# A change to a kernel

A Trainium2 kernel in raw Bass. Each change is traced through the code before it is run; then its result is given, and at the end why.

## The reference

~~~python
import numpy as np
import jax
import jax.numpy as jnp
def _softmax(x, axis=-1):
    return jax.nn.softmax(x, axis=axis)
def _gelu(x):
    return jax.nn.gelu(x, approximate=True)
def _silu(x):
    return jax.nn.silu(x)
def _sigmoid(x):
    return jax.nn.sigmoid(x)
def _layernorm(x, axis=-1, eps=1e-05):
    m = jnp.mean(x, axis=axis, keepdims=True)
    v = jnp.var(x, axis=axis, keepdims=True)
    return (x - m) / jnp.sqrt(v + eps)
def _scatter_add(tgt, idx, src, axis=0):
    return tgt.at[idx].add(src)
def _segment_sum(src, seg, n):
    return jax.ops.segment_sum(src, seg, n)
kernel_name = 'mk_adaln_ffn_d1_seqx_r4_f74301'
def setup_inputs(seed: int=0):
    np.random.seed(seed)
    _w = jnp.asarray
    def _rec_inputs():
        import jax
        import jax.numpy as jnp
        _rk = jax.random.key(seed)
        x = -1.394e-06 + 0.9999 * jax.random.normal(jax.random.fold_in(_rk, 1), (16, 256, 512), jnp.float32)
        _lenS = 256 - jax.random.randint(jax.random.fold_in(_rk, 7), (16,), 0, max(1, 256 // 4) + 1, jnp.int32)
        _lenS2 = 256 - jax.random.randint(jax.random.fold_in(_rk, 8), (16,), 0, max(1, 256 // 4) + 1, jnp.int32)
        cond_2048 = -0.00499425 + 1.0058 * jax.random.normal(jax.random.fold_in(_rk, 11), (16, 512), jnp.float32)
        return (x, cond_2048)
    x, cond_2048 = _rec_inputs()
    def _L0_cond_setup():
        import jax, jax.numpy as jnp
        import numpy as np
        B, T, D = (16, 128, 512)
        key = jax.random.key(seed)
        k0, k1, k2, k3 = jax.random.split(key, 4)
        scale = 1.0 / np.sqrt(D)
        return {'initial_state': jax.random.normal(k0, (B, D), jnp.float32), 'inputs': jax.random.normal(k1, (B, T, D), jnp.float32), 'W_ih': jax.random.normal(k2, (D, 3 * D), jnp.float32) * scale, 'W_hh': jax.random.normal(k3, (D, 3 * D), jnp.float32) * scale, 'b_ih': jnp.zeros((3 * D,), jnp.float32), 'b_hh': jnp.zeros((3 * D,), jnp.float32)}
    _L0_cond_all = _L0_cond_setup()
    _L0_cond_in = {k: v for k, v in _L0_cond_all.items() if k in ('W_ih', 'W_hh', 'b_ih', 'b_hh')}
    del _L0_cond_all
    def _L0_ffn_setup():
        import jax, jax.numpy as jnp
        import numpy as np
        IN_F, OUT_F = (512, 512)
        N_EXPERTS, RANK, TOP_K = (8, 128, 2)
        key = jax.random.key(seed)
        k_x, k_r, k_a, k_b = jax.random.split(key, 4)
        hidden_states = jax.random.normal(k_x, (4, 1024, IN_F), dtype=jnp.float32)
        router_w = jax.random.normal(k_r, (IN_F, N_EXPERTS), dtype=jnp.float32) * IN_F ** (-0.5)
        Wa = jax.random.normal(k_a, (N_EXPERTS, IN_F, RANK), dtype=jnp.float32) * IN_F ** (-0.5)
        Wb = jax.random.normal(k_b, (N_EXPERTS, RANK, OUT_F), dtype=jnp.float32) * RANK ** (-0.5)
        return {'hidden_states': hidden_states, 'router_w': router_w, 'Wa': Wa, 'Wb': Wb}
    _L0_ffn_all = _L0_ffn_setup()
    _L0_ffn_in = {k: v for k, v in _L0_ffn_all.items() if k in ('router_w', 'Wa', 'Wb')}
    del _L0_ffn_all
    return {'x': x, 'cond_2048': cond_2048, 'L0_cond_W_ih': _L0_cond_in['W_ih'], 'L0_cond_W_hh': _L0_cond_in['W_hh'], 'L0_cond_b_ih': _L0_cond_in['b_ih'], 'L0_cond_b_hh': _L0_cond_in['b_hh'], 'L0_ffn_router_w': _L0_ffn_in['router_w'], 'L0_ffn_Wa': _L0_ffn_in['Wa'], 'L0_ffn_Wb': _L0_ffn_in['Wb']}
def reference(x, cond_2048, L0_cond_W_ih, L0_cond_W_hh, L0_cond_b_ih, L0_cond_b_hh, L0_ffn_router_w, L0_ffn_Wa, L0_ffn_Wb):
    import jax
    import jax.numpy as jnp
    def _L0_cond_ref(initial_state, inputs, W_ih, W_hh, b_ih, b_hh):
        import jax, jax.numpy as jnp
        import numpy as np
        B, T, D = (16, 128, 512)
        def cell(h, x):
            gi = x @ W_ih + b_ih
            gh = h @ W_hh + b_hh
            i_r, i_z, i_n = jnp.split(gi, 3, axis=-1)
            h_r, h_z, h_n = jnp.split(gh, 3, axis=-1)
            r = jax.nn.sigmoid(i_r + h_r)
            z = jax.nn.sigmoid(i_z + h_z)
            n = jnp.tanh(i_n + r * h_n)
            h_new = (1.0 - z) * n + z * h
            return (h_new, h_new)
        xs = jnp.swapaxes(inputs, 0, 1)
        _, hs = jax.lax.scan(cell, initial_state, xs)
        return jnp.swapaxes(hs, 0, 1)
    def _L0_ffn_ref(hidden_states, router_w, Wa, Wb):
        import jax, jax.numpy as jnp
        import numpy as np
        IN_F, OUT_F = (512, 512)
        N_EXPERTS, RANK, TOP_K = (8, 128, 2)
        B, S, D = hidden_states.shape
        x = hidden_states.reshape(-1, D)
        norm = jnp.maximum(jnp.linalg.norm(x, axis=-1, keepdims=True), 1e-12)
        router_logits = x / norm @ router_w
        routing_weights = jax.nn.softmax(router_logits.astype(jnp.float32), axis=-1)
        rw, selected_experts = jax.lax.top_k(routing_weights, TOP_K)
        rw = rw / jnp.sum(rw, axis=-1, keepdims=True)
        rw = rw.astype(hidden_states.dtype)
        combine = jnp.sum(jax.nn.one_hot(selected_experts, N_EXPERTS, dtype=rw.dtype) * rw[..., None], axis=1)
        out = jnp.zeros((x.shape[0], OUT_F), dtype=hidden_states.dtype)
        for e in range(N_EXPERTS):
            out = out + combine[:, e, None] * (x @ Wa[e] @ Wb[e])
        return out.reshape(B, S, OUT_F)
    x = x + _L0_ffn_ref(_L0_cond_ref(cond_2048, x, L0_cond_W_ih, L0_cond_W_hh, L0_cond_b_ih, L0_cond_b_hh), L0_ffn_router_w, L0_ffn_Wa, L0_ffn_Wb)
    return x
_drawn_inputs = setup_inputs
def setup_inputs(seed=0):
    import zlib
    import numpy as np
    out = dict(_drawn_inputs(seed))
    spreads = {'L0_cond_b_ih': (0.0, 0.1), 'L0_cond_b_hh': (0.0, 0.1)}
    factors = {}
    for name, (base, spread) in spreads.items():
        noise = np.random.default_rng([zlib.crc32(name.encode()), seed]).standard_normal(out[name].shape)
        drawn = base * np.exp(spread * noise) if base else spread * noise
        out[name] = jnp.asarray(drawn.astype(out[name].dtype))
    for name, factor in factors.items():
        out[name] = (out[name] * factor).astype(out[name].dtype)
    return out
~~~

## The kernel

This version passes the check below. Parts that the changes do not touch are left out, as marked.

~~~python
from contextlib import ExitStack
import concourse.bass as bass
from concourse import mybir
F32 = mybir.dt.float32
F16 = mybir.dt.float16
BF16 = mybir.dt.bfloat16
U32 = mybir.dt.uint32
ALU = mybir.AluOpType
ACT = mybir.ActivationFunctionType
P = 128
PART_SCALE = 128.0
PROD_SCALE = PART_SCALE * PART_SCALE
TERMS = ((0, 0), (0, 1), (1, 0))
NORM_FLOOR = 1e-12
def wait(eng, sem, value):
    if isinstance(value, int) and value <= 0:
        return
    eng.wait_ge(sem, value)
def gru_moe_kernel(nc, x, cond, W_ih, W_hh, b_ih, b_hh, router_w, Wa, Wb, out):
    B, T, D = x.shape
    NE, _, R = Wa.shape
    K = D // P
    S = P // B
    NB = T // S
    G = 3 * P
# ... lines 26 to 29 left out
    with ExitStack() as ctx:
        def sb(name, shape, dt=F32):
            return ctx.enter_context(nc.sbuf_tensor(name, shape, dt))
        def ps(name, shape):
            return ctx.enter_context(nc.psum_tensor(name, shape, F32))
        def sem(name):
            return ctx.enter_context(nc.semaphore(name))
# ... lines 37 to 49 left out
        bias_hh = sb("bias_hh", [P, 2, D])
        bias_in = sb("bias_in", [P, 3, D])
        bias_hn = sb("bias_hn", [P, P])
        ident = sb("ident", [P, P], F16)
        ones = sb("ones", [P, 1])
        half_pow = sb("half_pow", [P, 1])
        expert_no = sb("expert_no", [P, NE])
        cond_sb = sb("cond_sb", [P, P])
        cond_t = sb("cond_t", [P, K, 32])
        xin = sb("xin", [P, S // 2, P])
        xt = sb("xt", [P, K, S // 2, 32])
        xp = sb("xp", [P, 2, K, P], F16)
        gi_n = sb("gi_n", [P, D])
        gi_t = sb("gi_t", [P, D])
        gi_p = sb("gi_p", [P, K, 2, 2, P], F16)
        seed = sb("seed", [P, 2, S // 2, G], F16)
        in_nat = sb("in_nat", [P, S // 2, P])
        st = sb("st", [P, 2, 2, K, 32], F16)
        hist = sb("hist", [P, K, S, B])
        rr = sb("rr", [P, P])
        zz = sb("zz", [P, P])
        omz = sb("omz", [P, P])
        rhn = sb("rhn", [P, P])
        npre = sb("npre", [P, P])
# ... lines 74 to 99 left out
        gates = [ps(f"gates{i}", [P, 4 * P]) for i in range(2)]
# ... lines 101 to 103 left out
        gibank = ps("gibank", [P, 4 * P])
# ... lines 105 to 112 left out
        bias_step = sem("bias_step")
        xin_loaded = sem("xin_loaded")
# ... lines 115 to 119 left out
        gi_biased = sem("gi_biased")
        gi_hi_ready = sem("gi_hi_ready")
        gi_lo_ready = sem("gi_lo_ready")
        seed_placed = [sem(f"seed{r}_placed") for r in range(4)]
        in_placed = [sem(f"in{r}_placed") for r in range(4)]
        seeds_done = sem("seeds_done")
        gates_done = sem("gates_done")
        r_ready = sem("r_ready")
        z_ready = sem("z_ready")
        omz_ready = sem("omz_ready")
        rhn_ready = sem("rhn_ready")
        npre_ready = sem("npre_ready")
# ... lines 132 to 157 left out
        N_CONST = 6
        SQ_STEPS, TOP_STEPS, RN_STEPS, COMB_STEPS = 3, 5, 2, 4
        N_XIN = 16 * 2 * K
        N_PLACE = 16 * K
        SPLITS = []
        def split_ih(k):
            for g in range(3):
                SPLITS.append((wih_loaded[k], 16, wih32[:, k, g, :, :].rearrange("p j c -> p (j c)"),
                               [wih[:, p, k, g, :] for p in range(2)]))
        def split_hh(k):
            for g in range(3):
                SPLITS.append((whh_loaded[k], 16, whh32[:, k, g, :, :],
                               [whh[:, p, k, :, g * P:(g + 1) * P] for p in range(2)]))
# ... lines 171 to 175 left out
        N_GRU_SPLITS = len(SPLITS)
        STATE_AT, X_AFTER, BIAS_AT = N_GRU_SPLITS - 8, N_GRU_SPLITS - 6, N_GRU_SPLITS - 3
# ... lines 178 to 182 left out
        LATE_SPLITS = [[N_GRU_SPLITS + n for n in ns] for ns in ([], [0], [1], [2], [3, 4], [5, 6], [7, 8], [])]
        PER_GATE = K * len(TERMS)
        GI_GATES = (2, 0, 1)
        GI_WORK = ((1, 6, 12), (1, 12, 16), (1, 16, 20), (1, 20, 24), (1, 24, 30), (1, 30, 36), (2, 0, 2), (2, 2, 6))
        SEED_WORK = {0: 1, 3: 2, 5: 3, 7: 4}
        block = ctx.enter_context(nc.Block())
        @block.sync
        def _(sp):
            def load_x(blk, n):
                wait(sp, x_turned, n)
                for j in range(K):
                    for q in range(2):
                        p0 = 32 * j + B * q
                        sp.dma_start(xin[p0:p0 + B, :, :], x_parts[blk, j, q]).then_inc(xin_loaded, 16)
            def load_residual(f):
                wait(sp, acc_done, f * NE)
                sp.dma_start(xres[:, :], x_blocks[f]).then_inc(xres_loaded, 16)
            def store(f):
                wait(sp, acc_done, (f + 1) * NE)
                sp.dma_start(out_blocks[f], outb[:, :]).then_inc(out_sent, 16)
            ih_rows = W_ih.rearrange("(j k c) n -> k j c n", j=K, k=K)
            def load_ih(k):
                sp.dma_start(wih32[:, k, :, :, :].rearrange("p g j c -> p (g j c)"), ih_rows[k]
                             ).then_inc(wih_loaded[k], 16)
# ... lines 207 to 223 left out
                sp.dma_start(rw32[:, k, :], router_w.rearrange("(j k c) e -> k j c e", j=K, k=K)[k]
                             ).then_inc(rw_loaded, 16)
            load_x(1, 1)
            def place_n(b, r):
                if isinstance(b, int) and b == 0:
                    wait(sp, gi_biased, 1)
                else:
                    wait(sp, npre_ready, (b - 1) * S + 2 * r + 2)
                for j in range(K):
                    sp.dma_start(in_nat[32 * j:32 * j + 32, r, :], gi_n[32 * r:32 * r + 32, j * P:(j + 1) * P]
                                 ).then_inc(in_placed[r], 16)
            def place_seed(b, r):
                if r == 0:
                    wait(sp, gi_lo_ready, 2 * (b + 1))
                else:
                    wait(sp, seeds_done, (b - 1) * (S // 2) + r + 1)
                for j in range(K):
                    sp.dma_start(seed[32 * j:32 * j + 32, :, r, 0:2 * P],
                                 gi_p[32 * r:32 * r + 32, j, :, :, :].rearrange("p t g c -> p t (g c)")
                                 ).then_inc(seed_placed[r], 16)
            for r in range(4):
                place_n(0, r)
            for r in range(4):
                place_seed(0, r)
            load_x(2, 2)
            wait(sp, weights_split, N_GRU_SPLITS)
            sp.dma_start(wb32, Wb.rearrange("e r n -> r e n")).then_inc(wb_loaded, 16)
            for k in range(K):
                for j in range(K):
                    d0 = j * P + k * 32
                    sp.dma_start(wa32[32 * j:32 * j + 32, k, :, :],
                                 Wa[:, d0:d0 + 32, :].rearrange("e p r -> p e r")).then_inc(wa_loaded, 16)
            def block_of(i, later, ffn=True):
                if ffn:
                    load_residual(i - 1)
                for r in range(2):
                    place_n(i + 1, r)
                for r in range(4):
                    place_seed(i + 1, r)
                for r in range(2, 4):
                    place_n(i + 1, r)
                load_x(later, i + 3)
                if ffn:
                    store(i - 1)
            block_of(0, 3, ffn=False)
            with sp.Fori(1, NB - 3) as i:
                block_of(i, i + 3)
            for i in range(NB - 3, NB):
                block_of(i, 0)
            load_residual(NB - 1)
            store(NB - 1)
            wait(sp, out_sent, 16 * NB)
            for r in range(4):
                wait(sp, in_placed[r], N_PLACE * (NB + 1))
                wait(sp, seed_placed[r], N_PLACE * (NB + 1))
            wait(sp, xin_loaded, N_XIN * (NB + 3))
        @block.gpsimd
        def _(pool):
            nc.gpsimd.memset(cond_sb[:, :], 0.0).then_inc(consts_ready, 1)
            nc.gpsimd.memset(st[:, :, :, :, :], 0.0).then_inc(consts_ready, 1)
            nc.gpsimd.memset(ident[:, :], 0.0).then_inc(consts_ready, 1)
            nc.gpsimd.memset(ones[:, :], 1.0).then_inc(consts_ready, 1)
            nc.gpsimd.memset(half_pow[:, :], 0.5).then_inc(consts_ready, 1)
            pool.wait_ge(consts_ready, 3)
            nc.gpsimd.affine_select(out=ident[:, :], in_=ident[:, :], compare_op=ALU.not_equal, fill=PART_SCALE,
                                    base=0, pattern=[[-1, P]], channel_multiplier=1).then_inc(consts_ready, 1)
            nc.gpsimd.iota(expert_no[:, :], pattern=[[1, NE]], base=0, channel_multiplier=0,
                           allow_small_or_imprecise_dtypes=True).then_inc(consts_ready, 1)
            def square(f):
                wait(pool, h_ready, (f + 1) * S + 1)
                h = hist[:, :, :, :].rearrange("p k s b -> p (k s b)")
                nc.gpsimd.tensor_tensor(sq[:, :], h, h, ALU.mult).then_inc(sq_step, 1)
                wait(pool, sq_step, f * SQ_STEPS + 1)
                nc.gpsimd.tensor_tensor(sq2[:, :], sq[:, 0:2 * P], sq[:, 2 * P:4 * P], ALU.add).then_inc(sq_step, 1)
                wait(pool, sq_step, f * SQ_STEPS + 2)
                wait(pool, ssum_done, f)
                nc.gpsimd.tensor_tensor(sqs[:, :], sq2[:, 0:P], sq2[:, P:2 * P], ALU.add).then_inc(sq_step, 1)
            def root(f):
                wait(pool, router_read, 2 * (f + 1))
                nc.gpsimd.tensor_tensor(norm[:, :], ssum[:, :], half_pow[:, :], ALU.pow).then_inc(norm_ready, 1)
            with pool.Fori(1, NB + 1) as i:
                square(i - 1)
                root(i - 1)
        @block.scalar
        def _(act):
# ... lines 309 to 311 left out
            def split_x(n):
                wait(act, x_turned, n + 1)
                wait(act, gi_done, 3 * n)
                nc.scalar.activation(xp[:, 0, :, :].rearrange("p k c -> p (k c)"),
                                     xt[:, :, :, :].rearrange("p k r c -> p (k r c)"), ACT.Copy,
                                     scale=PART_SCALE).then_inc(xhi_ready, 1)
            def gru_step(n, s):
                g = gates[s // 2 % 2]
                wait(act, gates_done, n + 1)
                nc.scalar.activation(rr[:, :], g[:, 0:P], ACT.Sigmoid, scale=1 / PROD_SCALE).then_inc(r_ready, 1)
                wait(act, rhn_ready, n + 1)
                nc.scalar.activation(zz[:, :], g[:, P:2 * P], ACT.Sigmoid, scale=1 / PROD_SCALE).then_inc(z_ready, 1)
                nc.scalar.activation(omz[:, :], g[:, P:2 * P], ACT.Sigmoid, scale=-1 / PROD_SCALE
                                     ).then_inc(omz_ready, 1)
                wait(act, npre_ready, n + 1)
                nc.scalar.activation(nn[:, :], npre[:, :], ACT.Tanh, scale=1 / PROD_SCALE).then_inc(n_ready, 1)
            def split_gates(b, c):
                wait(act, gi_biased, 3 * b + c + 1)
                for r in range(4):
                    wait(act, seed_placed[r], N_PLACE * b)
                nc.scalar.activation(gi_p[:, :, 0, c - 1, :], gi_t[:, :].rearrange("p (j c) -> p j c", c=P), ACT.Copy,
                                     scale=1 / PART_SCALE).then_inc(gi_hi_ready, 1)
            def split_states(f):
                wait(act, h_ready, (f + 1) * S + 1)
                wait(act, y_done, f * NE)
                nc.scalar.activation(hf[:, 0, :, :], hist[:, :, :, :].rearrange("p k s b -> p k (s b)"),
                                     ACT.Copy).then_inc(hfhi_ready, 1)
            def split_y(m, e):
                wait(act, y_done, m + 1)
                wait(act, o_done, m - 1 if e else m)
                nc.scalar.activation(y[:, e % 2, 0, :], ybank[e % 2][:, 0:P], ACT.Copy,
                                     scale=1 / PART_SCALE).then_inc(yhi_ready, 1)
            def weigh(f):
                wait(act, rnorm_step, (f + 1) * RN_STEPS)
                wait(act, top_step, (f + 1) * TOP_STEPS)
                nc.scalar.activation(wt[:, :], gap[:, :], ACT.Sigmoid, scale=rnorm[:, :]).then_inc(wt_ready, 1)
            def block_of(i, gru=True, ffn=True):
                for s in range(S):
                    if s == 0 and ffn:
                        split_states(i - 1)
                    if gru:
                        gru_step(i * S + s, s)
                        if s == 3:
                            split_gates(i + 1, 1)
                        if s == 5:
                            split_gates(i + 1, 2)
                            split_x(i + 2)
                    if not ffn:
                        for n in LATE_SPLITS[s]:
                            split_weights(n)
                    if ffn:
                        if s <= 6:
                            split_y((i - 1) * NE + s, s)
                        if s == 1:
                            weigh(i - 1)
                        if s == 6:
                            split_y((i - 1) * NE + 7, 7)
            def split_weights(n):
                loaded, count, src, (hi, _) = SPLITS[n]
                wait(act, loaded, count)
                nc.scalar.activation(hi, src, ACT.Copy, scale=PART_SCALE).then_inc(hi_split, 1)
            for n in range(N_GRU_SPLITS):
                split_weights(n)
                if n == X_AFTER:
                    split_x(0)
            split_gates(0, 1)
            split_gates(0, 2)
            split_x(1)
            block_of(0, ffn=False)
            with act.Fori(1, NB) as i:
                block_of(i)
            block_of(NB, gru=False)
        @block.vector
        def _(dve):
            def turn_x(n):
                wait(dve, xin_loaded, N_XIN * (n + 1))
                wait(dve, xhi_ready, n)
                wait(dve, xlo_ready, n)
                nc.vector.transpose(xt[:, :, :, :].rearrange("p k r c -> p r k c"),
                                    xin[:, :, :].rearrange("p r (k c) -> p r k c", c=32)).then_inc(x_turned, 1)
            def split_x(n):
                wait(dve, xhi_ready, n + 1)
                nc.vector.scalar_tensor_tensor(out=xp[:, 1, :, :].rearrange("p k c -> p (k c)"),
                                               in0=xt[:, :, :, :].rearrange("p k r c -> p (k r c)"),
                                               scalar=PART_SCALE, in1=xp[:, 0, :, :].rearrange("p k c -> p (k c)"),
                                               op0=ALU.mult, op1=ALU.subtract).then_inc(xlo_ready, 1)
            def bias_gate(b, c):
                wait(dve, gi_done, 3 * b + c + 1)
                if c == 0:
                    for r in range(4):
                        wait(dve, in_placed[r], N_PLACE * b)
                else:
                    wait(dve, gi_lo_ready, 2 * b + c - 1)
                nc.vector.tensor_tensor(gi_t[:, :] if c else gi_n[:, :], gibank[:, :], bias_in[:, GI_GATES[c], :],
                                        ALU.add).then_inc(gi_biased, 1)
            def split_gates(b, c):
                wait(dve, gi_hi_ready, 2 * b + c)
                nc.vector.scalar_tensor_tensor(out=gi_p[:, :, 1, c - 1, :],
                                               in0=gi_t[:, :].rearrange("p (j c) -> p j c", c=P),
                                               scalar=1 / PART_SCALE, in1=gi_p[:, :, 0, c - 1, :],
                                               op0=ALU.mult, op1=ALU.subtract).then_inc(gi_lo_ready, 1)
            def gru_step(n, s, i, ffn):
                g = gates[s // 2 % 2]
                q, q1 = s % 2, (s + 1) % 2
                if q == 0:
                    wait(dve, in_placed[s // 2], N_PLACE * (i + 1))
                wait(dve, r_ready, n + 1)
                nc.vector.tensor_tensor(rhn[:, :], rr[:, :], g[:, 2 * P:3 * P], ALU.mult).then_inc(rhn_ready, 1)
                wait(dve, rhn_ready, n + 1)
                nc.vector.tensor_tensor(npre[:, :], rhn[:, :], in_nat[:, s // 2, :], ALU.add).then_inc(npre_ready, 1)
                wait(dve, z_ready, n + 1)
                nc.vector.transpose(zt[:, :, :].rearrange("p k c -> p (k c)"), zz[:, :]).then_inc(z_turned, 1)
                wait(dve, n_ready, n + 1)
                nc.vector.scalar_tensor_tensor(out=u[:, :], in0=omz[:, :], scalar=PART_SCALE, in1=nn[:, :],
                                               op0=ALU.mult, op1=ALU.mult).then_inc(u_ready, 1)
                wait(dve, z_turned, n + 1)
                nc.vector.tensor_tensor(v[:, :, :], zt[:, :, B * q:B * q + B], hist[:, :, (s - 1) % S, :],
                                        ALU.mult).then_inc(v_ready, 1)
                wait(dve, u_ready, n + 1)
                nc.vector.transpose(ut[:, :, :].rearrange("p k c -> p (k c)"), u[:, :]).then_inc(u_turned, 1)
                wait(dve, u_turned, n + 1)
                uTq = ut[:, :, B * q:B * q + B]
                nc.vector.tensor_tensor(st[:, q1, 0, :, B * q1:B * q1 + B], uTq, v[:, :, :],
                                        ALU.add).then_inc(hhi_ready, 1)
                if s == 0 and ffn:
                    wait(dve, hfhi_ready, i)
                    wait(dve, hflo_ready, i)
                    wait(dve, sq_step, (i - 1) * SQ_STEPS + 1)
                nc.vector.tensor_tensor(hist[:, :, s, :], uTq, v[:, :, :], ALU.add).then_inc(h_ready, 1)
                wait(dve, h_ready, n + 2)
                nc.vector.tensor_tensor(st[:, q1, 1, :, B * q1:B * q1 + B], hist[:, :, s, :],
                                        st[:, q1, 0, :, B * q1:B * q1 + B], ALU.subtract).then_inc(hlo_ready, 1)
            def split_states(f):
                wait(dve, hfhi_ready, f + 1)
                nc.vector.tensor_tensor(hf[:, 1, :, :], hist[:, :, :, :].rearrange("p k s b -> p k (s b)"),
                                        hf[:, 0, :, :], ALU.subtract).then_inc(hflo_ready, 1)
# ... lines 448 to 484 left out
            def add_expert(f, e):
# ... lines 486 to 494 left out
                nc.vector.scalar_tensor_tensor(out=(outb if e == NE - 1 else acc)[:, :], in0=bank[:, :],
                                               scalar=comb[:, e:e + 1], in1=(xres if e == 0 else acc)[:, :],
                                               op0=ALU.mult, op1=ALU.add).then_inc(acc_done, 1)
            def block_of(i, gru=True, ffn=True):
                f = i - 1
                for s in range(S):
                    if s == 0 and ffn:
                        split_states(f)
                    if gru:
                        gru_step(i * S + s, s, i, ffn)
                        if s == 0:
                            bias_gate(i + 1, 0)
                        if s == 3:
                            bias_gate(i + 1, 1)
                            split_gates(i + 1, 1)
                        if s == 4:
                            turn_x(i + 2)
                        if s == 5:
                            bias_gate(i + 1, 2)
                            split_gates(i + 1, 2)
                            split_x(i + 2)
                    if not ffn:
                        for n in LATE_SPLITS[s]:
                            split_weights(n)
                    if ffn:
                        if s <= 6:
                            split_y(f * NE + s, s)
                        if s == 6:
                            split_y(f * NE + 7, 7)
                        if s == 0:
                            rank_experts(f)
                        if s == 1:
                            invert_norm(f)
                            combine(f)
                        if s >= 1:
                            add_expert(f, s - 1)
                        if s == 7:
                            add_expert(f, 7)
            def prepare_biases():
                dve.wait_ge(bias_loaded, 16 * 6)
                nc.vector.tensor_tensor(bias_ih[:, 0:2, :], bias_ih[:, 0:2, :], bias_hh[:, :, :], ALU.add
                                        ).then_inc(bias_step, 1)
                for r in range(4):
                    nc.vector.tensor_scalar(seed[:, 0, r, 2 * P:3 * P], bias_hn[:, :], PART_SCALE, None, ALU.mult
                                            ).then_inc(bias_step, 1)
                dve.wait_ge(bias_step, 5)
                nc.vector.tensor_scalar(bias_in[:, :, :], bias_ih[:, :, :], PROD_SCALE, None, ALU.mult
                                        ).then_inc(bias_step, 1)
                for r in range(4):
                    nc.vector.scalar_tensor_tensor(out=seed[:, 1, r, 2 * P:3 * P], in0=bias_hn[:, :],
                                                   scalar=PART_SCALE, in1=seed[:, 0, r, 2 * P:3 * P],
                                                   op0=ALU.mult, op1=ALU.subtract).then_inc(bias_step, 1)
            def prepare_state():
                dve.wait_ge(cond_loaded, 16 * K)
                nc.vector.transpose(cond_t[:, :, :].rearrange("p k c -> p (k c)"), cond_sb[:, :]).then_inc(cond_turned, 1)
                dve.wait_ge(cond_turned, 1)
                nc.vector.tensor_scalar(hist[:, :, S - 1, :], cond_t[:, :, 0:B], PART_SCALE, None, ALU.mult
                                        ).then_inc(h_ready, 1)
                dve.wait_ge(h_ready, 1)
                dve.wait_ge(consts_ready, 2)
                nc.vector.tensor_copy(st[:, 0, 0, :, 0:B], hist[:, :, S - 1, :]).then_inc(hhi_ready, 1)
                dve.wait_ge(hhi_ready, 1)
                nc.vector.tensor_tensor(st[:, 0, 1, :, 0:B], hist[:, :, S - 1, :], st[:, 0, 0, :, 0:B],
                                        ALU.subtract).then_inc(hlo_ready, 1)
            def split_weights(n):
                _, _, src, (hi, lo) = SPLITS[n]
                wait(dve, hi_split, n + 1)
                nc.vector.scalar_tensor_tensor(out=lo, in0=src, scalar=PART_SCALE, in1=hi, op0=ALU.mult,
                                               op1=ALU.subtract).then_inc(weights_split, 1)
            for n in range(N_GRU_SPLITS):
                if n == BIAS_AT:
# ... lines 566 to 570 left out
                    turn_x(0)
                if n == X_AFTER:
                    split_x(0)
            dve.wait_ge(bias_step, 10)
            for c in range(3):
                bias_gate(0, c)
                if c:
                    split_gates(0, c)
            turn_x(1)
            split_x(1)
            block_of(0, ffn=False)
# ... lines 582 to 585 left out
        def _(pe):
            def inputs_part(b, m0, m1):
                for m in range(m0, m1):
                    c, k, t = m // PER_GATE, m % PER_GATE // len(TERMS), m % len(TERMS)
                    ph, pw = TERMS[t]
                    if m == 0:
                        wait(pe, xhi_ready, b + 1)
                        wait(pe, xlo_ready, b + 1)
                    if m % PER_GATE == 0:
                        wait(pe, gi_biased, 3 * b + c)
                    mm = nc.tensor.matmul(gibank[:, :], xp[:, ph, k, :], wih[:, pw, k, GI_GATES[c], :],
                                          start=(m % PER_GATE == 0), stop=((m + 1) % PER_GATE == 0))
                    if (m + 1) % PER_GATE == 0:
                        mm.then_inc(gi_done, 1)
            def start_pair(b, r):
                wait(pe, seed_placed[r], N_PLACE * (b + 1))
                for part in range(2):
                    mm = nc.tensor.matmul(gates[r % 2][:, 0:G], ident[:, :], seed[:, part, r, :], start=(part == 0),
                                          stop=False, skip_group_check=True)
                mm.then_inc(seeds_done, 1)
            def state_part(n, s):
                g = gates[s // 2 % 2]
                for ph, pw in TERMS:
                    if pw == 0:
                        wait(pe, (hhi_ready, hlo_ready)[ph], n + 1)
                    for k in range(K):
                        for j in range(K):
                            mm = nc.tensor.matmul(g[32 * j:32 * j + 32, 0:G], st[:, s % 2, ph, k, :],
                                                  whh[:, pw, k, j, :], start=False, stop=True,
                                                  skip_group_check=True)
                mm.then_inc(gates_done, 1)
            def logits(f):
                wait(pe, hfhi_ready, f + 1)
                wait(pe, hflo_ready, f + 1)
                wait(pe, router_read, 2 * f)
                n = 0
                for k in range(K):
                    for ph, pw in TERMS:
                        mm = nc.tensor.matmul(rbank[:, 0:NE], hf[:, ph, k, :], rw[:, pw, k, :], start=(n == 0),
                                              stop=(n == 3 * K - 1), skip_group_check=True)
                        n += 1
                mm.then_inc(logits_done, 1)
            def sum_squares(f):
                wait(pe, sq_step, (f + 1) * SQ_STEPS)
                nc.tensor.matmul(rbank[:, NE:NE + 1], sqs[:, :], ones[:, :], start=False, stop=True,
                                 skip_group_check=True).then_inc(ssum_done, 1)
            def expert_down(f, e):
                m = f * NE + e
                wait(pe, ylo_ready, m - 1 if e else m)
                n = 0
                for k in range(K):
                    for ph, pw in TERMS:
                        mm = nc.tensor.matmul(ybank[e % 2][:, 0:P], wa[:, pw, k, e, :], hf[:, ph, k, :],
                                              start=(n == 0), stop=(n == 3 * K - 1))
                        n += 1
                mm.then_inc(y_done, 1)
            def expert_up(f, e):
                m = f * NE + e
                bank = obank[e % 2]
                wait(pe, ylo_ready, m + 1)
                wait(pe, acc_done, m - 1 if e else m)
                for n, (ph, pw) in enumerate(TERMS):
                    mm = nc.tensor.matmul(bank[:, :], y[:, e % 2, ph, :], wb[:, pw, e, :], start=(n == 0),
                                          stop=(n == 2))
                mm.then_inc(o_done, 1)
            def block_of(i, gru=True, ffn=True):
                f = i - 1
                for s in range(S):
                    n = i * S + s
                    if gru:
                        state_part(n, s)
                    if gru:
                        ahead, m0, m1 = GI_WORK[s]
                        inputs_part(i + ahead, 0 if s == 0 and not ffn else m0, m1)
                    if ffn:
                        if s == 0:
                            logits(f)
                        if s <= 6:
                            expert_down(f, s)
                        if s == 6:
                            expert_down(f, 7)
                        if s == 7:
                            expert_up(f, 6)
                    if gru and s in SEED_WORK:
                        start_pair(i + SEED_WORK[s] // 4, SEED_WORK[s] % 4)
                    if ffn:
                        if s == 0:
                            sum_squares(f)
                        if 1 <= s <= 6:
                            expert_up(f, s - 1)
                        if s == 7:
                            expert_up(f, 7)
            pe.wait_ge(consts_ready, N_CONST + 1)
            pe.wait_ge(weights_split, N_GRU_SPLITS)
            inputs_part(0, 0, 3 * PER_GATE)
            pe.wait_ge(bias_step, 10)
            start_pair(0, 0)
            block_of(0, ffn=False)
            pe.wait_ge(weights_split, len(SPLITS))
            with pe.Fori(1, NB) as i:
                block_of(i)
            block_of(NB, gru=False)
_INS = ['x', 'cond_2048', 'L0_cond_W_ih', 'L0_cond_W_hh', 'L0_cond_b_ih', 'L0_cond_b_hh', 'L0_ffn_router_w',
        'L0_ffn_Wa', 'L0_ffn_Wb']
def kernel(**inputs):
# ... lines 691 to 695 left out
    for name in _INS:
        a = np.ascontiguousarray(inputs[name])
        arrays[f"in_{name}"] = a
        args.append(nc.dram_tensor(f"in_{name}", a.shape, mybir.dt.from_np(a.dtype), kind="ExternalInput").ap())
    shape = inputs['x'].shape
    args.append(nc.dram_tensor("out_0", shape, F32, kind="ExternalOutput").ap())
# ... lines 702 to 704 left out
~~~

## The check

Each version is built for the chip and then run in the instruction-level simulator with its race detector on. The run must end, and the outputs must be finite and agree with the reference within bounds. A version can fail by a data race, a semaphore race, a deadlock, NaN or inf, wrong values, a read of memory that it has not written, or a refusal by the build. The simulator fills memory that was never written with NaN and refuses most reads of bytes that still belong to an earlier tile.

## Change 1, to the kernel above

~~~diff
--- before.py
+++ after.py
@@ -50,6 +50,7 @@
         bias_hh = sb("bias_hh", [P, 2, D])
         bias_in = sb("bias_in", [P, 3, D])
         bias_hn = sb("bias_hn", [P, P])
+        hn_p = sb("hn_p", [P, 2, P], F16)
         ident = sb("ident", [P, P], F16)
         ones = sb("ones", [P, 1])
         half_pow = sb("half_pow", [P, 1])
@@ -59,11 +60,9 @@
         xin = sb("xin", [P, S // 2, P])
         xt = sb("xt", [P, K, S // 2, 32])
         xp = sb("xp", [P, 2, K, P], F16)
-        gi_n = sb("gi_n", [P, D])
-        gi_t = sb("gi_t", [P, D])
-        gi_p = sb("gi_p", [P, K, 2, 2, P], F16)
-        seed = sb("seed", [P, 2, S // 2, G], F16)
-        in_nat = sb("in_nat", [P, S // 2, P])
+        gi32 = sb("gi32", [P, 3, D])
+        gi_p = sb("gi_p", [P, 2, K, 3, P], F16)
+        in_nat = sb("in_nat", [P, 2, P])
         st = sb("st", [P, 2, 2, K, 32], F16)
         hist = sb("hist", [P, K, S, B])
         rr = sb("rr", [P, P])
@@ -120,9 +119,8 @@
         gi_biased = sem("gi_biased")
         gi_hi_ready = sem("gi_hi_ready")
         gi_lo_ready = sem("gi_lo_ready")
-        seed_placed = [sem(f"seed{r}_placed") for r in range(4)]
-        in_placed = [sem(f"in{r}_placed") for r in range(4)]
         seeds_done = sem("seeds_done")
+        in_copied = sem("in_copied")
         gates_done = sem("gates_done")
         r_ready = sem("r_ready")
         z_ready = sem("z_ready")
@@ -158,7 +156,6 @@
         N_CONST = 6
         SQ_STEPS, TOP_STEPS, RN_STEPS, COMB_STEPS = 3, 5, 2, 4
         N_XIN = 16 * 2 * K
-        N_PLACE = 16 * K
         SPLITS = []
         def split_ih(k):
             for g in range(3):
@@ -183,8 +180,11 @@
         LATE_SPLITS = [[N_GRU_SPLITS + n for n in ns] for ns in ([], [0], [1], [2], [3, 4], [5, 6], [7, 8], [])]
         PER_GATE = K * len(TERMS)
         GI_GATES = (2, 0, 1)
-        GI_WORK = ((1, 6, 12), (1, 12, 16), (1, 16, 20), (1, 20, 24), (1, 24, 30), (1, 30, 36), (2, 0, 2), (2, 2, 6))
-        SEED_WORK = {0: 1, 3: 2, 5: 3, 7: 4}
+        GI_WORK = ((1, 7, 9), (1, 9, 12), (1, 12, 17), (1, 17, 24), (1, 24, 29), (1, 29, 36), (2, 0, 3), (2, 3, 7))
+        SEED_WORK = {0: 1, 2: 2, 4: 3, 7: 4}
+        BIAS_WORK = {1: (0,), 3: (1,), 5: (2,)}
+        SPLIT_WORK = {4: (0, 1), 6: (2,)}
+        TURN_X_AT, SPLIT_X_AT = 2, 5
         block = ctx.enter_context(nc.Block())
         @block.sync
         def _(sp):
@@ -224,27 +224,6 @@
                 sp.dma_start(rw32[:, k, :], router_w.rearrange("(j k c) e -> k j c e", j=K, k=K)[k]
                              ).then_inc(rw_loaded, 16)
             load_x(1, 1)
-            def place_n(b, r):
-                if isinstance(b, int) and b == 0:
-                    wait(sp, gi_biased, 1)
-                else:
-                    wait(sp, npre_ready, (b - 1) * S + 2 * r + 2)
-                for j in range(K):
-                    sp.dma_start(in_nat[32 * j:32 * j + 32, r, :], gi_n[32 * r:32 * r + 32, j * P:(j + 1) * P]
-                                 ).then_inc(in_placed[r], 16)
-            def place_seed(b, r):
-                if r == 0:
-                    wait(sp, gi_lo_ready, 2 * (b + 1))
-                else:
-                    wait(sp, seeds_done, (b - 1) * (S // 2) + r + 1)
-                for j in range(K):
-                    sp.dma_start(seed[32 * j:32 * j + 32, :, r, 0:2 * P],
-                                 gi_p[32 * r:32 * r + 32, j, :, :, :].rearrange("p t g c -> p t (g c)")
-                                 ).then_inc(seed_placed[r], 16)
-            for r in range(4):
-                place_n(0, r)
-            for r in range(4):
-                place_seed(0, r)
             load_x(2, 2)
             wait(sp, weights_split, N_GRU_SPLITS)
             sp.dma_start(wb32, Wb.rearrange("e r n -> r e n")).then_inc(wb_loaded, 16)
@@ -253,30 +232,18 @@
                     d0 = j * P + k * 32
                     sp.dma_start(wa32[32 * j:32 * j + 32, k, :, :],
                                  Wa[:, d0:d0 + 32, :].rearrange("e p r -> p e r")).then_inc(wa_loaded, 16)
-            def block_of(i, later, ffn=True):
-                if ffn:
-                    load_residual(i - 1)
-                for r in range(2):
-                    place_n(i + 1, r)
-                for r in range(4):
-                    place_seed(i + 1, r)
-                for r in range(2, 4):
-                    place_n(i + 1, r)
-                load_x(later, i + 3)
-                if ffn:
-                    store(i - 1)
-            block_of(0, 3, ffn=False)
+            load_x(3, 3)
             with sp.Fori(1, NB - 3) as i:
-                block_of(i, i + 3)
-            for i in range(NB - 3, NB):
-                block_of(i, 0)
-            load_residual(NB - 1)
-            store(NB - 1)
+                load_residual(i - 1)
+                load_x(i + 3, i + 3)
+                store(i - 1)
+            for i in range(NB - 3, NB + 1):
+                load_residual(i - 1)
+                if i < NB - 1:
+                    load_x(0, i + 3)
+                store(i - 1)
             wait(sp, out_sent, 16 * NB)
-            for r in range(4):
-                wait(sp, in_placed[r], N_PLACE * (NB + 1))
-                wait(sp, seed_placed[r], N_PLACE * (NB + 1))
-            wait(sp, xin_loaded, N_XIN * (NB + 3))
+            wait(sp, xin_loaded, N_XIN * (NB + 2))
         @block.gpsimd
         def _(pool):
             nc.gpsimd.memset(cond_sb[:, :], 0.0).then_inc(consts_ready, 1)
@@ -318,19 +285,21 @@
             def gru_step(n, s):
                 g = gates[s // 2 % 2]
                 wait(act, gates_done, n + 1)
-                nc.scalar.activation(rr[:, :], g[:, 0:P], ACT.Sigmoid, scale=1 / PROD_SCALE).then_inc(r_ready, 1)
+                nc.scalar.activation(rr[:, :], g[:, P:2 * P], ACT.Sigmoid, scale=1 / PROD_SCALE).then_inc(r_ready, 1)
                 wait(act, rhn_ready, n + 1)
-                nc.scalar.activation(zz[:, :], g[:, P:2 * P], ACT.Sigmoid, scale=1 / PROD_SCALE).then_inc(z_ready, 1)
-                nc.scalar.activation(omz[:, :], g[:, P:2 * P], ACT.Sigmoid, scale=-1 / PROD_SCALE
+                nc.scalar.activation(zz[:, :], g[:, 2 * P:3 * P], ACT.Sigmoid, scale=1 / PROD_SCALE).then_inc(z_ready, 1)
+                nc.scalar.activation(omz[:, :], g[:, 2 * P:3 * P], ACT.Sigmoid, scale=-1 / PROD_SCALE
                                      ).then_inc(omz_ready, 1)
                 wait(act, npre_ready, n + 1)
                 nc.scalar.activation(nn[:, :], npre[:, :], ACT.Tanh, scale=1 / PROD_SCALE).then_inc(n_ready, 1)
             def split_gates(b, c):
                 wait(act, gi_biased, 3 * b + c + 1)
-                for r in range(4):
-                    wait(act, seed_placed[r], N_PLACE * b)
-                nc.scalar.activation(gi_p[:, :, 0, c - 1, :], gi_t[:, :].rearrange("p (j c) -> p j c", c=P), ACT.Copy,
+                wait(act, seeds_done, b * (S // 2))
+                nc.scalar.activation(gi_p[:, 0, :, c, :], gi32[:, c, :].rearrange("p (j c) -> p j c", c=P), ACT.Copy,
                                      scale=1 / PART_SCALE).then_inc(gi_hi_ready, 1)
+            def copy_in(b, r):
+                wait(act, seeds_done, b * (S // 2) + r + 1)
+                nc.scalar.activation(in_nat[:, r % 2, :], gates[r % 2][:, 0:P], ACT.Copy).then_inc(in_copied, 1)
             def split_states(f):
                 wait(act, h_ready, (f + 1) * S + 1)
                 wait(act, y_done, f * NE)
@@ -351,10 +320,11 @@
                         split_states(i - 1)
                     if gru:
                         gru_step(i * S + s, s)
-                        if s == 3:
-                            split_gates(i + 1, 1)
-                        if s == 5:
-                            split_gates(i + 1, 2)
+                        if s in SEED_WORK:
+                            copy_in(i + SEED_WORK[s] // (S // 2), SEED_WORK[s] % (S // 2))
+                        for c in SPLIT_WORK.get(s, ()):
+                            split_gates(i + 1, c)
+                        if s == SPLIT_X_AT:
                             split_x(i + 2)
                     if not ffn:
                         for n in LATE_SPLITS[s]:
@@ -374,9 +344,10 @@
                 split_weights(n)
                 if n == X_AFTER:
                     split_x(0)
-            split_gates(0, 1)
-            split_gates(0, 2)
+            for c in range(3):
+                split_gates(0, c)
             split_x(1)
+            copy_in(0, 0)
             block_of(0, ffn=False)
             with act.Fori(1, NB) as i:
                 block_of(i)
@@ -397,28 +368,22 @@
                                                op0=ALU.mult, op1=ALU.subtract).then_inc(xlo_ready, 1)
             def bias_gate(b, c):
                 wait(dve, gi_done, 3 * b + c + 1)
-                if c == 0:
-                    for r in range(4):
-                        wait(dve, in_placed[r], N_PLACE * b)
-                else:
-                    wait(dve, gi_lo_ready, 2 * b + c - 1)
-                nc.vector.tensor_tensor(gi_t[:, :] if c else gi_n[:, :], gibank[:, :], bias_in[:, GI_GATES[c], :],
-                                        ALU.add).then_inc(gi_biased, 1)
+                wait(dve, gi_lo_ready, 3 * b + c - 2)
+                nc.vector.tensor_tensor(gi32[:, c, :], gibank[:, :], bias_in[:, GI_GATES[c], :], ALU.add
+                                        ).then_inc(gi_biased, 1)
             def split_gates(b, c):
-                wait(dve, gi_hi_ready, 2 * b + c)
-                nc.vector.scalar_tensor_tensor(out=gi_p[:, :, 1, c - 1, :],
-                                               in0=gi_t[:, :].rearrange("p (j c) -> p j c", c=P),
-                                               scalar=1 / PART_SCALE, in1=gi_p[:, :, 0, c - 1, :],
+                wait(dve, gi_hi_ready, 3 * b + c + 1)
+                nc.vector.scalar_tensor_tensor(out=gi_p[:, 1, :, c, :],
+                                               in0=gi32[:, c, :].rearrange("p (j c) -> p j c", c=P),
+                                               scalar=1 / PART_SCALE, in1=gi_p[:, 0, :, c, :],
                                                op0=ALU.mult, op1=ALU.subtract).then_inc(gi_lo_ready, 1)
             def gru_step(n, s, i, ffn):
                 g = gates[s // 2 % 2]
                 q, q1 = s % 2, (s + 1) % 2
-                if q == 0:
-                    wait(dve, in_placed[s // 2], N_PLACE * (i + 1))
                 wait(dve, r_ready, n + 1)
-                nc.vector.tensor_tensor(rhn[:, :], rr[:, :], g[:, 2 * P:3 * P], ALU.mult).then_inc(rhn_ready, 1)
+                nc.vector.tensor_tensor(rhn[:, :], rr[:, :], g[:, 3 * P:4 * P], ALU.mult).then_inc(rhn_ready, 1)
                 wait(dve, rhn_ready, n + 1)
-                nc.vector.tensor_tensor(npre[:, :], rhn[:, :], in_nat[:, s // 2, :], ALU.add).then_inc(npre_ready, 1)
+                nc.vector.tensor_tensor(npre[:, :], rhn[:, :], in_nat[:, s // 2 % 2, :], ALU.add).then_inc(npre_ready, 1)
                 wait(dve, z_ready, n + 1)
                 nc.vector.transpose(zt[:, :, :].rearrange("p k c -> p (k c)"), zz[:, :]).then_inc(z_turned, 1)
                 wait(dve, n_ready, n + 1)
@@ -502,17 +467,14 @@
                         split_states(f)
                     if gru:
                         gru_step(i * S + s, s, i, ffn)
-                        if s == 0:
-                            bias_gate(i + 1, 0)
-                        if s == 3:
-                            bias_gate(i + 1, 1)
-                            split_gates(i + 1, 1)
-                        if s == 4:
+                        for c in BIAS_WORK.get(s, ()):
+                            bias_gate(i + 1, c)
+                        if s == TURN_X_AT:
                             turn_x(i + 2)
-                        if s == 5:
-                            bias_gate(i + 1, 2)
-                            split_gates(i + 1, 2)
+                        if s == SPLIT_X_AT:
                             split_x(i + 2)
+                        for c in SPLIT_WORK.get(s, ()):
+                            split_gates(i + 1, c)
                     if not ffn:
                         for n in LATE_SPLITS[s]:
                             split_weights(n)
@@ -534,16 +496,14 @@
                 dve.wait_ge(bias_loaded, 16 * 6)
                 nc.vector.tensor_tensor(bias_ih[:, 0:2, :], bias_ih[:, 0:2, :], bias_hh[:, :, :], ALU.add
                                         ).then_inc(bias_step, 1)
-                for r in range(4):
-                    nc.vector.tensor_scalar(seed[:, 0, r, 2 * P:3 * P], bias_hn[:, :], PART_SCALE, None, ALU.mult
-                                            ).then_inc(bias_step, 1)
-                dve.wait_ge(bias_step, 5)
+                nc.vector.tensor_scalar(hn_p[:, 0, :], bias_hn[:, :], PART_SCALE, None, ALU.mult
+                                        ).then_inc(bias_step, 1)
+                dve.wait_ge(bias_step, 2)
                 nc.vector.tensor_scalar(bias_in[:, :, :], bias_ih[:, :, :], PROD_SCALE, None, ALU.mult
                                         ).then_inc(bias_step, 1)
-                for r in range(4):
-                    nc.vector.scalar_tensor_tensor(out=seed[:, 1, r, 2 * P:3 * P], in0=bias_hn[:, :],
-                                                   scalar=PART_SCALE, in1=seed[:, 0, r, 2 * P:3 * P],
-                                                   op0=ALU.mult, op1=ALU.subtract).then_inc(bias_step, 1)
+                nc.vector.scalar_tensor_tensor(out=hn_p[:, 1, :], in0=bias_hn[:, :], scalar=PART_SCALE,
+                                               in1=hn_p[:, 0, :], op0=ALU.mult, op1=ALU.subtract
+                                               ).then_inc(bias_step, 1)
             def prepare_state():
                 dve.wait_ge(cond_loaded, 16 * K)
                 nc.vector.transpose(cond_t[:, :, :].rearrange("p k c -> p (k c)"), cond_sb[:, :]).then_inc(cond_turned, 1)
@@ -571,11 +531,10 @@
                     turn_x(0)
                 if n == X_AFTER:
                     split_x(0)
-            dve.wait_ge(bias_step, 10)
+            dve.wait_ge(bias_step, 4)
             for c in range(3):
                 bias_gate(0, c)
-                if c:
-                    split_gates(0, c)
+                split_gates(0, c)
             turn_x(1)
             split_x(1)
             block_of(0, ffn=False)
@@ -598,19 +557,27 @@
                     if (m + 1) % PER_GATE == 0:
                         mm.then_inc(gi_done, 1)
             def start_pair(b, r):
-                wait(pe, seed_placed[r], N_PLACE * (b + 1))
+                wait(pe, gi_lo_ready, 3 * (b + 1))
+                g = gates[r % 2]
                 for part in range(2):
-                    mm = nc.tensor.matmul(gates[r % 2][:, 0:G], ident[:, :], seed[:, part, r, :], start=(part == 0),
-                                          stop=False, skip_group_check=True)
+                    nc.tensor.matmul(g[:, 3 * P:4 * P], ident[:, :], hn_p[:, part, :], start=(part == 0),
+                                     stop=False, skip_group_check=True)
+                for part in range(2):
+                    for j in range(K):
+                        mm = nc.tensor.matmul(g[32 * j:32 * j + 32, 0:3 * P], ident[:, 32 * r:32 * r + 32],
+                                              gi_p[:, part, j, :, :].rearrange("p g c -> p (g c)"),
+                                              start=(part == 0), stop=False, skip_group_check=True)
                 mm.then_inc(seeds_done, 1)
-            def state_part(n, s):
+            def state_part(n, s, i):
                 g = gates[s // 2 % 2]
+                if s % 2 == 0:
+                    wait(pe, in_copied, i * (S // 2) + s // 2 + 1)
                 for ph, pw in TERMS:
                     if pw == 0:
                         wait(pe, (hhi_ready, hlo_ready)[ph], n + 1)
                     for k in range(K):
                         for j in range(K):
-                            mm = nc.tensor.matmul(g[32 * j:32 * j + 32, 0:G], st[:, s % 2, ph, k, :],
+                            mm = nc.tensor.matmul(g[32 * j:32 * j + 32, P:4 * P], st[:, s % 2, ph, k, :],
                                                   whh[:, pw, k, j, :], start=False, stop=True,
                                                   skip_group_check=True)
                 mm.then_inc(gates_done, 1)
@@ -653,7 +620,9 @@
                 for s in range(S):
                     n = i * S + s
                     if gru:
-                        state_part(n, s)
+                        state_part(n, s, i)
+                    if gru and s in SEED_WORK:
+                        start_pair(i + SEED_WORK[s] // (S // 2), SEED_WORK[s] % (S // 2))
                     if gru:
                         ahead, m0, m1 = GI_WORK[s]
                         inputs_part(i + ahead, 0 if s == 0 and not ffn else m0, m1)
@@ -666,8 +635,6 @@
                             expert_down(f, 7)
                         if s == 7:
                             expert_up(f, 6)
-                    if gru and s in SEED_WORK:
-                        start_pair(i + SEED_WORK[s] // 4, SEED_WORK[s] % 4)
                     if ffn:
                         if s == 0:
                             sum_squares(f)
@@ -678,7 +645,7 @@
             pe.wait_ge(consts_ready, N_CONST + 1)
             pe.wait_ge(weights_split, N_GRU_SPLITS)
             inputs_part(0, 0, 3 * PER_GATE)
-            pe.wait_ge(bias_step, 10)
+            pe.wait_ge(bias_step, 4)
             start_pair(0, 0)
             block_of(0, ffn=False)
             pe.wait_ge(weights_split, len(SPLITS))
~~~

### Trace

1. Hunks in diff order.
- Buffers: `hn_p` [P,2,P] fp16 is new. `gi32` replaces `gi_n`/`gi_t`, `gi_p` becomes [P,2,K,3,P], `seed` goes, and `in_nat` shrinks to two slots.
- Semaphores: the `seed_placed` and `in_placed` lists and `N_PLACE` go; `in_copied` arrives.
- Schedules: `GI_WORK` and `SEED_WORK` change; `BIAS_WORK`, `SPLIT_WORK`, `TURN_X_AT` and `SPLIT_X_AT` are new.
- SP: placement DMAs are removed, the load loop is rewritten, and the final wait is `N_XIN * (NB + 2)`.
- ACT: gate columns move to P:3P, `split_gates` covers three gates, and `copy_in` is new.
- DVE: `bias_gate`, `split_gates`, the `rhn`/`npre` operands and `prepare_biases` change.
- PE: `start_pair` has ten matmuls, `state_part` writes `P:4P` and waits on `in_copied`, and `start_pair` is issued earlier.

2. Space and setup. The removed tiles outweigh the added ones per partition, so SBUF shrinks. In `prepare_biases` the increments are `bias_ih` 1, `hn_p[:,0]` 2, `bias_in` 3, `hn_p[:,1]` 4. The waits for 2 and 4 match, and both halves of `hn_p` are written before PE passes `bias_step` 4.

3. X loads. T=256, B=16, S=8, so NB=32. Loads 0..3 precede the loop, i=1..28 gives 4..31, and i=29,30 give 32,33. The total is 34 = NB+2. The last `turn_x(i+2)` is `turn_x(33)` at i=31, needing 34 groups, so the counts close. Load n waits for `x_turned` n, so two groups never share the semaphore in flight. Load 3 waits for `turn_x(2)` at s=2 of block 0, whose own data is load 2, issued earlier.

4. Could the input-gate schedule deadlock? For b=i+1, m=11 ends in the s=1 item (9,12), and DVE biases gate 0 at s=1. m=12 at s=2 waits for `gi_biased` 3b+1, already due. m=23 ends at s=3, where gate 1 is biased; m=24 at s=4 waits for 3b+2. m=35 ends at s=5, where gate 2 is biased; m=0 of i+2 at s=6 waits for 3(i+2) and `xhi_ready` i+3. ACT `split_x(i+2)` at s=5 waits for `gi_done` 3(i+2), reached at PE s=5. In block 0 the first item runs m=0..8, which covers what no earlier block did. No cycle appears.

5. Is `gi32` or `gi_p` overwritten early? `bias_gate(b,c)` waits for `gi_lo_ready` 3b+c-2 = 3(b-1)+c+1, the last reader of that slot. DVE's split follows ACT's through `gi_hi_ready`. ACT's split waits for `seeds_done` 4b, the end of all four pairs of block b-1. For b=1 that is 4, reached by `start_pair(0,3)` at s=4, and PE issues it before anything depending on the split. `start_pair(b,r)` needs `gi_lo_ready` 3(b+1): gates 0 and 1 split at s=4 and gate 2 at s=6, before s=7. This closes, including b=32.

6. `copy_in` and `in_nat`. `in_copied` is 1 before block 0, then 2, 3, 4 after s=0,2,4 and 5 after s=7. `state_part` asks for 4i+1, 4i+2, 4i+3, 4i+4 at s=0,2,4,6, each reachable. Could the copy at s=2 overwrite `in_nat[0]` while DVE reads it for step 1? ACT has waited for `npre_ready` of step 2, and DVE completed step 1 earlier in that chain. DVE's read follows the copy through `in_copied`, PE, `gates_done`, ACT and `r_ready`.

7. Could two engines meet in a gates bank? `start_pair(i,1)` follows `state_part(8i,0)`, which waited for `hhi_ready` and `hlo_ready` of the preceding step. That step needed `rhn`, `zz`, `omz` and `u`, so gates[1] has no reader. Pairs 2, 3 and next 0 follow steps 1, 3 and 6 likewise. ACT's copy then finishes before `state_part` writes that bank. At s=0 ACT copies gates[1] while DVE works on gates[0]. No race is found.

8. Layout and legality. `gi_p[:, part, j, :, :]` is 384 fp16 columns ordered n, r, z. The recurrent product lands r, z, n at P, 2P, 3P, matching the `rr`, `zz`, `omz` and `rhn` reads. `ident[:, 32*r:32*r+32]` selects rows 32r..32r+31, and the output starts at partition 32j, an allowed column tile. The scale is 128 × gi32/128, so `in_nat` keeps the PROD_SCALE form that `npre` needs.

9. What do the start flags do to one bank? `gates` is [P, 512] fp32, exactly 2 KiB. In `start_pair(0,0)`:
- `hn_p` part 0, start=True, columns 384:512, all partitions: bits cleared in the four quadrants, then set for 384:512.
- `hn_p` part 1 accumulates there, so those columns hold b_hn × 16384.
- `gi_p` part 0, j=0, start=True, columns 0:384 on partitions 0..31. The Trainium skill's PSUM page states that a first matmul clears the bits, not the data, over the whole 2 KiB bank on every quadrant written. Bits of 384:512 in quadrant 0 become clear, although the matmul does not write those columns.
- j=1,2,3 do the same to quadrants 1,2,3.
- `gi_p` part 1, start=False, adds only in 0:384, whose bits are set.

10. Does anything set the lost bits again before use? `copy_in` only reads. The next writer is `state_part` on `g[32j:32j+32, P:4P]` with start=False. At k=0, first term, columns 128:384 have the bit set and add to the seed. Columns 384:512 have it clear, so the product overwrites b_hn × 16384 and sets the bit; later terms add to the product alone. The suspicion does not close.

11. First trip and later. At step 0, `rhn = rr * g[:, 3P:4P]` equals r·(h W_hn) without r·b_hn. At step 1 the bank is not restarted, so its 16 rows, the other half of the 32-row pair, also lack the bias. Every pair in every block repeats this order. The old pair of matmuls over `0:G` covered all its columns with one start.

12. Size of the error. `setup_inputs` replaces b_hh by noise of spread 0.1, so the bias is not zero. With r near 0.5 the tanh argument is off by about 0.05 per unit, feeding all 256 steps, the routing and the experts. The values remain finite, since the overwritten cells hold valid products.

13. Weighing. The omitted lines (`add_expert`, `rank_experts` and others) are not touched by the diff. Waits, counts and loads close. The certain fault on every schedule is the lost candidate-gate hidden bias, caused by the `gi_p` start flags after the `hn_p` seeds. The forecast is finite, wrong outputs; the remaining doubt is only whether the bounds could absorb the shift.

Verdict before the run: it gives wrong values (chance of passing: 5 in 100).

### Result

The version gave wrong values.

~~~text
output 0 (16, 256, 512): relative error 7.859e-02 (under 2e-2 is asked for); farthest at (7, 176, 216): 0.17807815968990326 for -1.1460793018341064
~~~

## Trying a fix

Step 9 found it, with steps 10 and 11: the `gi_p` part 0 starts clear the `hn_p` columns' bits, so `state_part` overwrites b_hn. That fits finite output 0 with relative error 7.859e-02 against 2e-2, farthest at (7, 176, 216). The repair must start each bank once per pair.

~~~diff
--- before.py
+++ after.py
@@ -567,5 +567,5 @@
                         mm = nc.tensor.matmul(g[32 * j:32 * j + 32, 0:3 * P], ident[:, 32 * r:32 * r + 32],
                                               gi_p[:, part, j, :, :].rearrange("p g c -> p (g c)"),
-                                              start=(part == 0), stop=False, skip_group_check=True)
+                                              start=False, stop=False, skip_group_check=True)
                 mm.then_inc(seeds_done, 1)
             def state_part(n, s, i):
~~~

The first `hn_p` matmul clears the bank in all four quadrants and sets only columns 384:512. Part 0 of `gi_p` then overwrites clear columns 0:384, part 1 adds, and `state_part` adds to every seed, bias included. Columns 0:384 now rely on clear bits, as `sum_squares` does after `logits`. No wait, count or buffer changes. The remaining risk is a second value fault hidden behind the first. Chance of passing: 94 in 100.

The patched version passed the check.

The pass confirms the cause and cures the fault in the simulator; the patched version was not run on a chip. The change is kept whole, and the check found no other fault. "must start each bank once per pair" is too strong: `gi_p` part 0 could start each quadrant before unstarted `hn_p` matmuls. "`state_part` adds to every seed" is false: it writes only `P:4 * P`, so the seed in `0:P` is only copied.

## Why change 1 failed

The deciding rule is the Trainium skill's PSUM page: `first_mm` clears the written-bits, not the data, over the whole 2 KiB bank on each quadrant written, measured on trn2. By that page a chip would lose the bias too, with no error raised. Before the change a single start matmul over `0:G` wrote every seeded column, and the next start in that bank came only with the next pair, after the last `state_part` of this one.

The trace in hindsight. The trace's forecast was right, by the real cause. Steps 9 and 10 decided it, and they hold.

Step 6's counts of `in_copied` recount correctly. One clause of step 7 is inexact: "At s=0 ACT copies gates[1] while DVE works on gates[0]". ACT issues the copy after its wait for `npre_ready`, so DVE has already read gates[0] for that step, and its next read of gates[0] waits for an `r_ready` that ACT gives only after the copy. The conclusion of step 7 stands.

Step 12's "about 0.05 per unit" follows from spread 0.1 times r near 0.5, with r near 0.5 a guess. The failing result settles step 13's doubt whether the bounds absorb the shift: they do not. The patched version, differing in one line, bears out in the simulator that the waits, counts and loads of steps 3 to 8 close.

To carry over. When one seed matmul is split into several that write different columns of one PSUM bank, check that no later start flag in the same quadrants clears the bits of columns already seeded and still to be accumulated on.
